# A change to a kernel

A Trainium2 kernel in Tile. Each change is traced through the code before it is run; then its result is given, and at the end why.

## The inputs

From the reference program:

~~~python
kernel_name = 'mk_perceiver_d2_seqx_r4_9baca3'
~~~

The reference program's inputs, by name, type and shape:

~~~text
x: float32 [1, 128, 256]
ctx_1024: float32 [1, 12544, 256]
mask_BxSxS2_bf1: bool [1, 128, 12544]
L0_xattn_Wq: float32 [256, 256]
L0_xattn_Wkv: float32 [256, 512]
L0_xattn_Wo: float32 [256, 256]
L0_attn_Wq: float32 [256, 768]
L0_attn_Wk: float32 [256, 768]
L0_attn_Wv: float32 [256, 1536]
L0_attn_Wg: float32 [256, 1536]
L0_attn_Wo: float32 [1536, 256]
L0_attn_conv_q: float32 [768, 4]
L0_attn_conv_k: float32 [768, 4]
L0_attn_conv_v: float32 [1536, 4]
L0_attn_Wgk: float32 [256, 12]
L0_attn_Wb: float32 [256, 12]
L0_attn_b_b: float32 [12]
L0_attn_A_log: float32 [12]
L0_attn_dt_bias: float32 [12]
L0_attn_g_norm_weight: float32 [128]
L0_ffn_router_w: float32 [8, 256]
L0_ffn_router_b: float32 [8]
L0_ffn_expert_w: float32 [8, 256, 256]
L0_ffn_expert_b: float32 [8, 256]
L1_xattn_Wq: float32 [256, 256]
L1_xattn_bq: float32 [256]
L1_xattn_Wk: float32 [256, 256]
L1_xattn_bk: float32 [256]
L1_xattn_Wv: float32 [256, 256]
L1_xattn_bv: float32 [256]
L1_attn_Wqkv: float32 [768, 256]
L1_attn_Wout: float32 [256, 256]
L1_attn_Wgate: float32 [256, 256]
L1_attn_bgate: float32 [256]
L1_attn_decay_param: float32 [16]
L1_ffn_Wg: float32 [256, 8]
L1_ffn_bg: float32 [8]
L1_ffn_We: float32 [8, 256, 256]
L1_ffn_be: float32 [8, 256]
~~~

## The kernel

This version passes the check below. Parts that the changes do not touch are left out, as marked.

~~~python
from contextlib import ExitStack
from itertools import chain
import numpy as np
import concourse.bass as bass
import concourse.tile as tile
from concourse import mybir
from concourse._compat import with_exitstack
from concourse.masks import make_identity
F32 = mybir.dt.float32
BF16 = mybir.dt.bfloat16
I32 = mybir.dt.int32
AF = mybir.ActivationFunctionType
ALU = mybir.AluOpType
AX = mybir.AxisListType
PSUM = bass.MemoryType.PSUM
PE = mybir.EngineType.PE
S = 128
D = 256
KC = D // 128
M = 12544
BLOCKS = [(r, min(512, M - r)) for r in range(0, M, 512)]
NB = len(BLOCKS)
EARLY = 18
NH = 12
DK, DV = 64, 128
NE = 8
BIG = 1e30
LIMIT = 1e15
LEVELS = (1, 2, 4, 8, 16, 32, 64)
ROW = {}
# ... lines 31 to 34 left out
):
    ROW[_name] = slice(_at, _at + _n)
    _at += _n
NROW = _at
COL_BQ, COL_BK, COL_BGATE, COL_DECAY, COL_CONV = 0, 8, 10, 12, 14
NCOL = COL_CONV + 24 * 4
def perceiver_kernel(tc: tile.TileContext, a: dict, out: bass.AP):
    nc = tc.nc
    with tc.tile_pool(name="top", bufs=1) as top:
        y = top.tile([S, D], F32, name="y_out")
        bad = top.tile([1, 1], I32, name="bad")
        network(tc, a, y, bad)
        again = nc.values_load(
            bad, min_val=0, max_val=1, skip_runtime_bounds_check_because="the result of a comparison"
        )
        with tc.If(again > 0):
            network(tc, a, y, None)
        nc.sync.dma_start(out, y)
@with_exitstack
def network(ctx: ExitStack, tc: tile.TileContext, a: dict, y_out, bad):
    nc = tc.nc
    const = ctx.enter_context(tc.tile_pool(name="const", bufs=1))
    act = ctx.enter_context(tc.tile_pool(name="act", bufs=2))
    small = ctx.enter_context(tc.tile_pool(name="small", bufs=3))
    ring = ctx.enter_context(tc.tile_pool(name="ring", bufs=4))
    ctxp = ctx.enter_context(tc.tile_pool(name="ctx", bufs=1))
    def weights(src, cols):
        t = ring.tile([128, 1536], F32, tag="w", name="w")
        n = src.shape[0] // 128
        v = t[:, : n * cols].rearrange("p (k n) -> p k n", k=n)
        nc.sync.dma_start(v, src.rearrange("(k p) n -> p k n", p=128))
        return v
    x = act.tile([S, D], F32, tag="x", name="x_in")
    nc.sync.dma_start(x, a["x"])
    row = const.tile([128, NROW], F32, name="row")
    nc.gpsimd.dma_start(row, a["row"].partition_broadcast(128))
    col = const.tile([128, NCOL], F32, name="col")
    nc.gpsimd.dma_start(col, a["col"])
    ident = const.tile([128, 128], F32, name="ident")
    make_identity(nc, ident)
    eps = const.tile([128, 2], F32, name="eps")
    nc.gpsimd.memset(eps[:, 0:1], 1e-5)
    nc.gpsimd.memset(eps[:, 1:2], 1e-6)
    places = [
        ctxp.tile([128, n // 128 * 272], F32, tag=f"ctx{b}", name=f"ctx{b}")
        for b, n in enumerate([BLOCKS[0][1]] + [n for _, n in BLOCKS])
    ]
    ctx_blocks = [
        places[b + 1][:, : KC * n].rearrange("p (k n) -> p k n", k=KC) for b, (_, n) in enumerate(BLOCKS)
    ]
# ... lines 85 to 87 left out
    ]
    def load_ctx(b):
        r, n = BLOCKS[b]
        nc.sync.dma_start(
            ctx_blocks[b], a["ctxT"][:, r : r + n].rearrange("(k p) n -> p k n", p=128)
        )
    def rsqrt(dst, src, bias, scale=1.0):
        nc.scalar.activation(dst, src, AF.Ln, bias=bias, scale=scale)
        nc.scalar.activation(dst, dst, AF.Exp, scale=-0.5)
    def layernorm(x, psum, tag):
        stats = small.tile([S, 6], F32, tag="ln_stats", name="ln_stats")
        nc.vector.bn_stats(stats, x)
        mv = small.tile([S, 2], F32, tag="ln_mv", name="ln_mv")
        nc.vector.bn_aggr(mv, stats)
        rstd = small.tile([S, 1], F32, tag="ln_rstd", name="ln_rstd")
        rsqrt(rstd, mv[:, 1:2], eps[:S, 0:1])
        h = act.tile([S, D], F32, tag="h", name="h", bufs=1)
        nc.vector.tensor_scalar(h, x, mv[:, 0:1], rstd, ALU.subtract, ALU.mult)
        hT = act.tile([128, KC, S], F32, tag="hT", name="hT", bufs=1)
        pt = psum.tile([128, 512], F32, tag=tag, name="ln_pt")
        for k in range(KC):
            nc.tensor.transpose(pt[:, k * S : (k + 1) * S], h[:, k * 128 : (k + 1) * 128], ident)
        nc.vector.tensor_copy(hT.rearrange("p k s -> p (k s)"), pt[:, : KC * S])
        return hT
    def xattn0(x, ahead):
        H, DH = 4, 64
        with (
            tc.tile_pool(name="x0_w", bufs=1) as wp,
            tc.tile_pool(name="x0_kv", bufs=2) as kvp,
            tc.tile_pool(name="x0_p", bufs=6) as pp,
            tc.tile_pool(name="x0_s", bufs=2) as sp,
            tc.tile_pool(name="x0_sc", bufs=2, space=PSUM) as ps_sc,
            tc.tile_pool(name="x0_mm", bufs=3, space=PSUM) as ps_mm,
            tc.tile_pool(name="x0_ot", bufs=1, space=PSUM) as ps_ot,
            tc.manual_schedule(engines={PE}),
        ):
            wkv = wp.tile([128, KC, 2 * D], F32, name="wkv")
            nc.sync.dma_start(wkv, a["L0_xattn_Wkv"].rearrange("(k p) n -> p k n", p=128))
            load_ctx(0)
            wq = wp.tile([128, KC, D], F32, name="wq")
            nc.sync.dma_start(wq, a["L0_xattn_Wq"].rearrange("(k p) n -> p k n", p=128))
            load_ctx(1)
            o = wp.tile([S, H, DH], F32, name="o")
            nc.gpsimd.memset(o, 0.0)
            l = wp.tile([S, H], F32, name="l")
            nc.gpsimd.memset(l, 0.0)
            m_old = sp.tile([S, H], F32, tag="m", name="m_init")
            nc.gpsimd.memset(m_old, -BIG)
            kTs, vs, pend, ots = {}, {}, {}, {}
            def keys(b, m):
                n = BLOCKS[b][1]
                if m == 0:
                    kTs[b] = kvp.tile([128, 2, 512], F32, tag="kT", name="kT")[:, :, :n]
                pk = ps_mm.tile([128, 512], F32, tag="mm", name="pk")
                for k in range(KC):
                    nc.tensor.matmul(
                        pk[:, :n], wkv[:, k, m * 128 : (m + 1) * 128], ctx_blocks[b][:, k, :],
                        start=(k == 0), stop=(k == KC - 1),
                    )
                nc.scalar.copy(kTs[b][:, m, :], pk[:, :n])
            def values(b, c0):
                if c0 == 0:
                    vs[b] = kvp.tile([128, 4, D], F32, tag="v", name="v")
                pv = ps_mm.tile([128, 2, D], F32, tag="mm", name="pv")
                for c in range(2):
                    rows = slice((c0 + c) * 128, (c0 + c + 1) * 128)
                    for k in range(KC):
                        nc.tensor.matmul(
                            pv[:, c, :], ctx_blocks[b][:, k, rows], wkv[:, k, D:],
                            start=(k == 0), stop=(k == KC - 1),
                        )
                nc.vector.tensor_copy(vs[b][:, c0 : c0 + 2, :], pv)
            def scores(b, m_old):
                r, n = BLOCKS[b]
                msk = sp.tile([S, 512], mybir.dt.uint8, tag="msk", name="msk", bufs=3)[:, :n]
                nc.sync.dma_start(msk, a["mask"][:, r : r + n])
                mb = sp.tile([S, 512], F32, tag="mb", name="mb")[:, :n]
                nc.gpsimd.tensor_scalar(mb, msk, BIG, BIG, ALU.mult, ALU.subtract)
                m_new = sp.tile([S, H], F32, tag="m", name="m_new")
                nm = sp.tile([S, H], F32, tag="nm", name="nm")
                rs = sp.tile([S, H], F32, tag="rs", name="rs")
                kT = kTs.pop(b)
                ps = []
                for m in range(2):
                    sc = ps_sc.tile([S, 2, 512], F32, tag="sc", name="sc")
                    for q in range(2):
                        rows = slice(q * DH, (q + 1) * DH)
                        nc.tensor.matmul(
                            sc[:, q, :n], qT[rows, m, :], kT[rows, m, :], start=True, stop=True
                        )
                    for q in range(2):
                        h = 2 * m + q
                        p = pp.tile([S, 512], F32, tag="p", name="p")[:, :n]
                        nc.vector.tensor_tensor_reduce(
                            out=p, in0=sc[:, q, :n], in1=mb, scale=1.0, scalar=m_old[:, h : h + 1],
                            op0=ALU.add, op1=ALU.max, accum_out=m_new[:, h : h + 1],
                        )
                        ps.append(p)
                nc.vector.tensor_scalar_mul(nm, m_new, -1.0)
                for h, p in enumerate(ps):
                    nc.scalar.activation(
                        p, p, AF.Exp, bias=nm[:, h : h + 1], accum_out=rs[:, h : h + 1]
                    )
                corr = sp.tile([S, H], F32, tag="corr", name="corr", bufs=4)
                nc.vector.tensor_add(corr, m_old, nm)
                nc.scalar.activation(corr, corr, AF.Exp)
                nc.vector.tensor_mul(l, l, corr)
                nc.vector.tensor_add(l, l, rs)
                pend[b] = (ps, [], corr)
                return m_new
            def turn(b, h):
                nch = BLOCKS[b][1] // 128
                p = pend[b][0][h]
                pt = ps_mm.tile([128, 4, S], F32, tag="mm", name="pt")
                for c in range(nch):
                    nc.tensor.transpose(pt[:, c, :], p[:, c * 128 : (c + 1) * 128], ident)
                pT = pp.tile([128, 4, S], F32, tag="pT", name="pT", bufs=4)
                if h % 2 == 0:
                    nc.vector.tensor_copy(pT[:, :nch, :], pt[:, :nch, :])
                else:
                    nc.scalar.copy(pT[:, :nch, :], pt[:, :nch, :])
                pend[b][1].append(pT)
            def weigh(b):
                nch = BLOCKS[b][1] // 128
                v, pTs = vs.pop(b), pend[b][1]
                ot = ps_ot.tile([128, 2, S], F32, tag="ot", name="ot")
                for m in range(2):
                    for c in range(nch):
                        for q in range(2):
                            h = 2 * m + q
                            nc.tensor.matmul(
                                ot[q * DH : (q + 1) * DH, m, :], v[:, c, h * DH : (h + 1) * DH],
                                pTs[h][:, c, :], start=(c == 0), stop=(c == nch - 1),
                            )
                oT = sp.tile([128, 2, S], F32, tag="oT", name="oT")
                nc.scalar.copy(oT, ot)
                ots[b] = oT
            def gather(b):
                oT, corr = ots.pop(b), pend.pop(b)[2]
                pt = ps_mm.tile([128, 512], F32, tag="mm", name="po")
                for m in range(2):
                    nc.tensor.transpose(pt[:, m * S : (m + 1) * S], oT[:, m, :], ident)
                nc.vector.tensor_mul(o, o, corr.unsqueeze(2).to_broadcast([S, H, DH]))
                nc.vector.tensor_add(o, o, pt[:, :D].rearrange("p (h d) -> p h d", h=H))
# ... lines 232 to 234 left out
            qT = wp.tile([128, 2, S], F32, name="qT")
            for m in range(2):
                pq = ps_mm.tile([128, 512], F32, tag="mm", name="pq")
                for k in range(KC):
                    nc.tensor.matmul(
                        pq[:, :S], wq[:, k, m * 128 : (m + 1) * 128], hT[:, k, :],
                        start=(k == 0), stop=(k == KC - 1),
                    )
                nc.scalar.mul(qT[:, m, :], pq[:, :S], DH**-0.5)
            wo = wp.tile([128, KC, D], F32, name="wo")
            for b in range(NB + 1):
                if b + 2 < NB:
                    load_ctx(b + 2)
                if b < NB:
                    m_old = scores(b, m_old)
                if b in ahead:
                    ahead[b]()
                if b == 1:
                    nc.sync.dma_start(wo, a["L0_xattn_Wo"].rearrange("(k p) n -> p k n", p=128))
                mine = []
                if b + 1 < NB:
                    mine += [(keys, b + 1, 0), (keys, b + 1, 1)]
                if b < NB:
                    mine += [(values, b, c0) for c0 in range(0, BLOCKS[b][1] // 128, 2)]
                for i in range(4):
                    if i < len(mine):
                        f, *args = mine[i]
                        f(*args)
                    if i == 0 and b >= 2:
                        gather(b - 2)
                    if b >= 1:
                        turn(b - 1, i)
                if b >= 1:
                    weigh(b - 1)
            gather(NB - 1)
            nc.vector.reciprocal(l, l)
            nc.vector.tensor_mul(o, o, l.unsqueeze(2).to_broadcast([S, H, DH]))
            of = o.rearrange("p h d -> p (h d)")
            oT = wp.tile([128, KC, S], F32, name="oTs")
            pt = ps_mm.tile([128, 512], F32, tag="mm", name="pot")
            for k in range(KC):
                nc.tensor.transpose(pt[:, k * S : (k + 1) * S], of[:, k * 128 : (k + 1) * 128], ident)
            nc.vector.tensor_copy(oT.rearrange("p k s -> p (k s)"), pt[:, : KC * S])
            po = ps_mm.tile([128, 512], F32, tag="mm", name="po")
            for k in range(KC):
                nc.tensor.matmul(po[:, :D], oT[:, k, :], wo[:, k, :], start=(k == 0), stop=(k == KC - 1))
            y = act.tile([S, D], F32, tag="x", name="x_xattn0")
            nc.vector.tensor_add(y, x, po[:, :D])
            return y
    def delta_net(x, wqkv, wg, wo):
        with (
            tc.tile_pool(name="gd_c", bufs=1) as cp,
            tc.tile_pool(name="gd_big", bufs=6) as bigp,
            tc.tile_pool(name="gd_g", bufs=6) as gp,
            tc.tile_pool(name="gd_ps", bufs=6, space=PSUM) as psp,
        ):
            def big(name):
                t = bigp.tile([128, NH * 128], F32, tag="big", name=name)
                return t.rearrange("p (h n) -> p h n", h=NH)
            def bank(name):
                t = psp.tile([128, 512], F32, tag="ps", name=name)
                return t.rearrange("p (h n) -> p h n", h=4)
            def group(name, n=S):
                return gp.tile([128, 4, S + 3], F32, tag="g", name=name)[:, :, :n]
            gm = cp.tile([128, 10, 128], F32, name="gm")
            nc.sync.dma_start(gm, a["gmask"])
            m_le, m_gt, ones64 = gm[:, 7, :], gm[:, 8, :], gm[:, 9, :]
            wgb = cp.tile([128, KC, 2 * NH], F32, name="wgb")
            nc.sync.dma_start(wgb, a["L0_attn_Wgb"].rearrange("(k p) n -> p k n", p=128))
            hT = layernorm(x, psp, "ps")
            pgb = psp.tile([128, 512], F32, tag="ps", name="pgb")
            for k in range(KC):
                nc.tensor.matmul(pgb[:, : 2 * NH], hT[:, k, :], wgb[:, k, :], start=(k == 0), stop=(k == KC - 1))
            z = cp.tile([S, NH], F32, name="z")
            nc.vector.tensor_add(z, pgb[:, :NH], row[:, ROW["dt_bias"]])
            beta = cp.tile([S, NH], F32, name="beta")
            nc.vector.tensor_add(beta, pgb[:, NH : 2 * NH], row[:, ROW["b_b"]])
            ea = cp.tile([S, NH], F32, name="ea")
            nc.scalar.activation(ea, row[:, ROW["A_log"]], AF.Exp)
            y = cp.tile([S, NH], F32, name="y")
            nc.vector.scalar_tensor_tensor(y, z, -1.0, z, ALU.mult, ALU.min)
            nc.scalar.activation(y, y, AF.Exp)
            w = cp.tile([S, NH], F32, name="w")
            nc.vector.tensor_scalar_add(w, y, 2.0)
            nc.vector.reciprocal(w, w)
            nc.vector.tensor_mul(w, w, y)
            w2 = cp.tile([S, NH], F32, name="w2")
            nc.vector.tensor_mul(w2, w, w)
            ser = cp.tile([S, NH], F32, name="ser")
# ... lines 324 to 329 left out
            gk = cp.tile([S, NH], F32, name="gk")
# ... lines 331 to 470 left out
            var = cp.tile([S, NH], F32, name="var")
# ... lines 472 to 484 left out
            px = psp.tile([128, 512], F32, tag="ps", name="pout")
            for h in range(NH):
                nc.tensor.matmul(px[:, :D], oT[:, h, :], wo[h // 6][:, h % 6, :], start=(h == 0), stop=(h == NH - 1))
            y = act.tile([S, D], F32, tag="x", name="x_delta")
            nc.vector.tensor_add(y, x, px[:, :D])
            return y
    def experts(x, wr, bias_row, we, be_src, top, y=None):
        with (
            tc.tile_pool(name="moe", bufs=1) as mp,
            tc.tile_pool(name="moe_ps", bufs=2, space=PSUM) as psp,
            tc.tile_pool(name="moe_y", bufs=4, space=PSUM) as psy,
        ):
            def vec(name, n=NE):
                return mp.tile([S, n], F32, tag=name, name=name)
            be = mp.tile([NE, D], F32, name="be")
            nc.sync.dma_start(be, be_src)
            hT = layernorm(x, psp, "ps")
            pl = psp.tile([128, 512], F32, tag="ps", name="pl")
# ... lines 503 to 505 left out
            for q in range(NE // 2):
                py = psy.tile([128, 2, D], F32, tag="y", name="py")
# ... lines 508 to 549 left out
            pw = psp.tile([128, 512], F32, tag="ps", name="pw")
            nc.tensor.transpose(pw[:NE, :S], w, ident)
            wT = mp.tile([NE, S], F32, name="wT")
            nc.vector.tensor_copy(wT, pw[:NE, :S])
            pb = psp.tile([128, 512], F32, tag="ps", name="pb")
            nc.tensor.matmul(pb[:, :D], wT, be, start=True, stop=True)
            if y is None:
                y = act.tile([S, D], F32, tag="x", name="x_moe")
# ... lines 558 to 563 left out
    dram = ctx.enter_context(tc.tile_pool(name="dram", bufs=1, space=bass.MemoryType.DRAM))
    kds = [dram.tile([D, n], F32, tag=f"kd{b}", name=f"kd{b}") for b, (_, n) in enumerate(BLOCKS)]
    def keys1(b, m, kp, psp, tag):
        n = BLOCKS[b][1]
        pk = psp.tile([128, 512], F32, tag=tag, name="pk")[:, :n]
# ... lines 569 to 575 left out
        kd = kp.tile([128, 512], F32, tag="kh", name="kh")[:, :n]
        nc.scalar.activation(kd, pk, AF.Identity, bias=col[:, COL_BK + m : COL_BK + m + 1])
        nc.sync.dma_start(kds[b][m * 128 : (m + 1) * 128, :], kd)
        yield
    def values1(b, psp, tag):
# ... lines 581 to 583 left out
        for c0 in range(0, n // 128, 2):
            pv = psp.tile([128, 2, D], F32, tag=tag, name="pv")
# ... lines 586 to 595 left out
    def load1(kss, b):
        n = BLOCKS[b][1]
        src = kds[b].rearrange("(m j p d) n -> j p d m n", m=2, j=4, p=2)
        for j in range(4):
            for p in range(2):
                nc.sync.dma_start(kss[b % 3][32 * j : 32 * j + 16, :, p, :n], src[j, p])
    def weigh1(x, qs, kss, cp, sp, psp, tag, loaded):
        H, DH, G = 16, 16, 4
        with (
            tc.tile_pool(name="x1_e", bufs=2) as ep,
            tc.tile_pool(name="x1_st", bufs=3, space=PSUM) as ps_st,
        ):
            xb = cp.tile([S, D], F32, name="xb")
            nc.vector.tensor_add(xb, x, row[:S, ROW["bv"]])
            zl = cp.tile([1, 128], BF16, name="zl")
            nc.gpsimd.memset(zl, 0.0)
            zr = cp.tile([1, 512], BF16, name="zr")
            nc.gpsimd.memset(zr, 0.0)
            ot = psp.tile([128, G, S], F32, tag=tag, name="ot")
            nc.tensor.matmul(ot.rearrange("p g s -> p (g s)"), zl, zr, start=True, stop=False)
            def scores(b, c):
                e = ep.tile([128, 4, G, S], F32, tag="e", name="e")
                st = [ps_st.tile([128, 2, G, S], F32, tag="st", name="st") for _ in range(2)]
                for g in range(G):
                    for j in range(4):
                        r = slice(32 * j, 32 * j + 32)
                        nc.tensor.matmul(
                            st[j // 2][:, j % 2, g, :],
                            kss[b % 3][r, g // 2, g % 2, c * 128 : (c + 1) * 128], qs[r, g, :],
                            start=True, stop=True,
                        )
                for i in range(2):
                    nc.scalar.activation(
                        e[:, 2 * i : 2 * i + 2].rearrange("p j g s -> p (j g s)"),
                        st[i].rearrange("p j g s -> p (j g s)"), AF.Exp,
                    )
                return e
            def attend(b, c, e, last):
                v = val_blocks[b]
                for g in range(G):
                    for j in range(4):
                        nc.tensor.matmul(
                            ot[32 * j : 32 * j + DH + 1, g, :],
                            v[:, c, 8 * (g // 2) + 2 * j + g % 2, :], e[:, j, g, :],
                            start=False, stop=(last and g == G - 1),
                        )
# ... lines 642 to 654 left out
            oT = cp.tile([128, G, S], F32, name="oTs")
            nc.scalar.copy(oT, ot)
            pt = psp.tile([128, 512], F32, tag=tag, name="pt")
# ... lines 658 to 660 left out
            total = sp.tile([S, G, 4], F32, tag="total", name="total")
            nc.vector.tensor_copy(total, pt4[:, :, :, DH])
            den = sp.tile([S, G, 4], F32, tag="den", name="den")
            nc.vector.reciprocal(den, total)
            y = act.tile([S, D], F32, tag="x", name="x_xattn1")
            yh = y.rearrange("s (m j p d) -> s m p j d", m=2, j=4, p=2)
            for g in range(G):
                nc.vector.tensor_mul(
                    yh[:, g // 2, g % 2], pt4[:, g, :, :DH],
                    den[:, g].unsqueeze(2).to_broadcast([S, 4, DH]),
                )
            nc.vector.tensor_add(y, y, xb)
            return y, total
    def strips1(cp):
        kss = []
        for n in range(3):
            t = cp.tile([128, 2, 2, 512], F32, name=f"ks{n}")
            nc.gpsimd.memset(t, 1.0)
            kss.append(t)
        return kss
    def queries1(hT, dst, w, cb, psp):
        for g in range(4):
            pq = psp.tile([128, 512], F32, tag="mm", name="pq")
            for k in range(KC):
                nc.tensor.matmul(
                    pq[:, :S], w[:, k, g * 128 : (g + 1) * 128], hT[:, k, :],
                    start=(k == 0), stop=(k == KC - 1),
                )
            nc.vector.tensor_scalar(
                dst[:, g, :], pq[:, :S], col[:, cb + g : cb + g + 1], 0.25, ALU.add, ALU.mult
            )
    def against(mx, qs, cp, psp):
        mpad = cp.tile([S, 2, 2, 4, 32], F32, name="mpad")
        nc.gpsimd.memset(mpad, 0.0)
        for m in range(2):
            for p in range(2):
                nc.vector.tensor_scalar_mul(
                    mpad[:, m, p, :, 16:17], mx[:, 8 * m + p : 8 * m + p + 7 : 2].unsqueeze(2), -1.0
                )
        pm = psp.tile([128, 512], F32, tag="mm", name="pm")
        for g in range(4):
            nc.tensor.transpose(
                pm[:, g * S : (g + 1) * S],
                mpad[:, g // 2, g % 2, :, :].rearrange("p j d -> p (j d)"), ident,
            )
        nc.vector.tensor_add(qs, qs, pm.rearrange("p (g s) -> p g s", g=4))
    def xattn1_first(x, wq, kp, psp, tag, rest):
        H, G = 16, 4
        with (
            tc.tile_pool(name="x1_c", bufs=1) as cp,
            tc.tile_pool(name="x1_s", bufs=2) as sp,
        ):
            qs = cp.tile([128, G, S], F32, name="qs")
            kss = strips1(cp)
            load1(kss, 0)
            load1(kss, 1)
            with (
                tc.tile_pool(name="x1_mm", bufs=2, space=PSUM) as ps_mm,
                tc.tile_pool(name="x1_sa", bufs=2, space=PSUM) as ps_sa,
            ):
                hT = layernorm(x, ps_mm, "mm")
                queries1(hT, qs, wq, COL_BQ + G, ps_mm)
                mx = sp.tile([S, H], F32, tag="mx", name="mx")
                mxh = mx.rearrange("s (m i q p) -> s i q m p", m=2, i=2, q=2)
                sa = [ps_sa.tile([S, 2, G, 128], F32, tag="sa", name="sa") for _ in range(2)]
                for g in range(G):
                    for j in range(4):
                        r = slice(32 * j, 32 * j + 32)
                        nc.tensor.matmul(
                            sa[j // 2][:, j % 2, g, :], qs[r, g, :], kss[0][r, g // 2, g % 2, :128],
                            start=True, stop=True,
                        )
                for i in range(2):
                    nc.vector.tensor_reduce(
                        mxh[:, i], sa[i].rearrange("s q (m p) n -> s q m p n", m=2), AX.X, ALU.max
                    )
                against(mx, qs, cp, ps_mm)
            rest()
            y, total = weigh1(x, qs, kss, cp, sp, psp, tag, 2)
            ok = sp.tile([S, H], F32, tag="ok", name="ok")
            nc.vector.tensor_scalar(ok, total.rearrange("s g j -> s (g j)"), LIMIT, None, ALU.is_lt)
            least = sp.tile([S, 1], F32, tag="least", name="least")
            nc.vector.tensor_reduce(least, ok, AX.X, ALU.min)
            pf = psp.tile([128, 512], F32, tag=tag, name="pf")
            nc.tensor.transpose(pf[:1, :S], least, ident)
            all_ok = sp.tile([1, 1], F32, tag="all_ok", name="all_ok")
            nc.vector.tensor_reduce(all_ok, pf[:1, :S], AX.X, ALU.min)
            nc.vector.tensor_scalar(bad, all_ok, 0.5, None, ALU.is_lt)
            return y
    def xattn1(x, wq):
        H, DH, G = 16, 16, 4
        with (
            tc.tile_pool(name="x1_c", bufs=1) as cp,
            tc.tile_pool(name="x1_s", bufs=2) as sp,
        ):
            qz = cp.tile([128, G, S], F32, name="qz")
            qs = cp.tile([128, G, S], F32, name="qs")
            mall = cp.tile([S, H, NB], F32, name="mall")
            kss = strips1(cp)
            with (
                tc.tile_pool(name="x1_k", bufs=3) as kp,
                tc.tile_pool(name="x1_sa", bufs=3, space=PSUM) as ps_sa,
                tc.tile_pool(name="x1_mm", bufs=2, space=PSUM) as ps_mm,
            ):
                hT = layernorm(x, ps_mm, "mm")
                for n, dst in enumerate((qz, qs)):
                    queries1(hT, dst, wq[n], COL_BQ + G * n, ps_mm)
                def fetch(b):
                    n = BLOCKS[b][1]
                    kd = kp.tile([128, KC, 512], F32, tag="kd", name="kd")[:, :, :n]
                    nc.sync.dma_start(kd, kds[b].rearrange("(m p) n -> p m n", p=128))
                    return kd
                def largest(b, kd, m, p):
                    n = BLOCKS[b][1]
                    sa = [ps_sa.tile([S, 2, 512], F32, tag="sa", name="sa") for _ in range(2)]
                    for j in range(4):
                        r = slice(32 * j, 32 * j + 32)
                        nc.tensor.matmul(
                            sa[j // 2][:, j % 2, :n], qz[r, 2 * m + p, :], kd[r, m, :],
                            start=True, stop=True,
                        )
                    for i in range(2):
                        h = 8 * m + 4 * i + p
                        nc.vector.tensor_reduce(
                            mall[:, h : h + 3 : 2, b], sa[i][:, :, :n], AX.X, ALU.max
                        )
                with tc.manual_schedule(engines={PE}):
# ... lines 788 to 801 left out
                mx = sp.tile([S, H], F32, tag="mx", name="mx")
                nc.vector.tensor_reduce(mx, mall, AX.X, ALU.max)
                against(mx, qs, cp, ps_mm)
            with tc.tile_pool(name="x1_ot", bufs=2, space=PSUM) as ps_ot:
                return weigh1(x, qs, kss, cp, sp, ps_ot, "ot", 0)[0]
    def decay_attention(x, wqkv, wgo):
        with (
            tc.tile_pool(name="da", bufs=1) as dp,
            tc.tile_pool(name="da_ps", bufs=1, space=PSUM) as psp,
        ):
            ones16 = dp.tile([128, 128], F32, name="ones16")
            nc.sync.dma_start(ones16, a["ones16"])
            decay = dp.tile([128, KC], F32, name="decay")
# ... lines 815 to 818 left out
            for n in range(3):
                pq = psp.tile([128, KC, S], F32, tag=f"pq{n}", name=f"pq{n}")
# ... lines 821 to 829 left out
            for n in range(2):
                t = dp.tile([128, KC, S], F32, name=f"phi{n}")
# ... lines 832 to 836 left out
            v = dp.tile([128, KC, S], F32, name="v")
            nc.scalar.copy(v, proj[2])
            kv = dp.tile([128, KC, S], F32, name="kv")
            nc.vector.tensor_mul(kv, k_, v)
            rkv = dp.tile([128, KC, S], F32, name="rkv")
            rks = dp.tile([128, KC, S], F32, name="rks")
# ... lines 843 to 848 left out
            pd = psp.tile([128, KC, S], F32, tag="pd", name="pd")
            nc.tensor.matmul(pd, ones16, rks, start=True, stop=True)
            den = dp.tile([128, KC, S], F32, name="den")
            nc.vector.tensor_scalar_max(den, pd, 1e-6)
            nc.vector.reciprocal(den, den)
            o = dp.tile([128, KC, S], F32, name="o")
            nc.vector.tensor_mul(o, rkv, den)
            gate = dp.tile([128, KC, S], F32, name="gate")
            pg = psp.tile([128, KC, S], F32, tag="pg", name="pg")
# ... lines 858 to 870 left out
            po = psp.tile([128, 512], F32, tag="po", name="po")
            for k in range(KC):
                nc.tensor.matmul(po[:, :D], o[:, k, :], wgo[:, k, D:], start=(k == 0), stop=(k == KC - 1))
            y = act.tile([S, D], F32, tag="x", name="x_decay")
            nc.vector.tensor_add(y, x, po[:, :D])
            return y
    gd = []
    ahead = {
        4 + 2 * n: lambda name=name, c=c: gd.append(weights(a[name][:, c : c + 768], 768))
        for n, (name, c) in enumerate(
            (name, c) for name in ("L0_attn_Wqk", "L0_attn_Wv") for c in (0, 768)
        )
    }
    wr = []
    for n, r in enumerate(("L0_ffn_router_w", "L1_ffn_Wg")):
        t = const.tile([128, KC, NE], F32, name=f"wr{n}")
        nc.gpsimd.dma_start(t, a[r].rearrange("(k p) n -> p k n", p=128))
        wr.append(t)
    wk1 = const.tile([128, KC, D], F32, name="wk1")
    nc.gpsimd.dma_start(wk1, a["L1_xattn_Wk"].rearrange("(k p) n -> p k n", p=128))
    wv1 = const.tile([128, KC, D], F32, name="wv1")
    nc.gpsimd.dma_start(wv1, a["L1_xattn_Wv"].rearrange("(k p) n -> p k n", p=128))
    x = xattn0(x, ahead)
    with (
        tc.tile_pool(name="k1", bufs=3) as kp,
        tc.tile_pool(name="k1_ps", bufs=2, space=PSUM) as psp,
    ):
        def make(blocks, vals):
            for b in blocks:
                for m in range(KC):
                    for _ in keys1(b, m, kp, psp, "pk"):
                        pass
                if vals:
                    for _ in values1(b, psp, "pk"):
                        pass
        wg_d = [weights(a["L0_attn_Wg"][:, n * 512 : (n + 1) * 512], 512) for n in range(3)]
        wo_d = [weights(a["L0_attn_Wo"][n * 768 : (n + 1) * 768], D) for n in range(2)]
        x = delta_net(x, gd, wg_d, wo_d)
        we0 = [weights(a["L0_ffn_expert_w"][:, n * 512 : (n + 1) * 512], 512) for n in range(NE // 2)]
        x = experts(x, wr[0], row[:, ROW["router_b"]], we0, a["L0_ffn_expert_b"], 1)
        if bad is not None:
            make(range(4), True)
            wq1 = weights(a["L1_xattn_Wq"][:, 512:], 512)
            x = xattn1_first(x, wq1, kp, psp, "pk", lambda: make(range(4, NB), True))
        else:
            make(range(EARLY), False)
    if bad is None:
        wq1 = [weights(a["L1_xattn_Wq"][:, n * 512 : (n + 1) * 512], 512) for n in range(2)]
        x = xattn1(x, wq1)
    wda = [weights(a["L1_attn_W"][:, : 3 * D], 3 * D), weights(a["L1_attn_W"][:, 3 * D :], 2 * D)]
    x = decay_attention(x, *wda)
    we1 = [weights(a["L1_ffn_We"][:, n * 512 : (n + 1) * 512], 512) for n in range(NE // 2)]
    experts(x, wr[1], row[:, ROW["bg"]], we1, a["L1_ffn_be"], 2, y_out)
def _shape_constants():
    i = np.arange(128)[:, None]
    t = np.arange(128)[None, :]
    masks = [(t // (2 * s) == i // (2 * s)) & (t // s % 2 == 1) & (i // s % 2 == 0) for s in LEVELS]
    masks += [i <= t, i > t, i // DK == t // DK]
    gmask = np.stack(masks, axis=1).astype(np.float32)
    return gmask, (i // 16 == t // 16).astype(np.float32)
def _pairs(w):
    w = w.reshape(*w.shape[:-1], 2, 4, 2, 16)
    out = np.zeros((*w.shape[:-4], 2, 2, 4, 2, 16), w.dtype)
    for p in range(2):
        out[..., :, p, :, p, :] = w[..., :, :, p, :]
    return out.reshape(*out.shape[:-5], 512)
def _strips(w):
    w = w.reshape(*w.shape[:-1], 2, 4, 2, 16)
    out = np.zeros((*w.shape[:-4], 2, 2, 4, 2, 16), w.dtype)
    for p in range(2):
        out[..., :, p, :, 0, :] = w[..., :, :, p, :]
    return out.reshape(*out.shape[:-5], 512)
def _laid_out(i):
    i = {k: np.asarray(v) for k, v in i.items()}
    f32 = np.float32
    gmask, ones16 = _shape_constants()
    row = np.zeros(NROW, f32)
    for name, v in (
        ("b_b", i["L0_attn_b_b"]), ("A_log", i["L0_attn_A_log"]), ("dt_bias", i["L0_attn_dt_bias"]),
        ("g_norm", i["L0_attn_g_norm_weight"]), ("router_b", i["L0_ffn_router_b"]),
        ("bg", i["L1_ffn_bg"]), ("bv", i["L1_xattn_bv"]), ("iota", np.arange(NE, dtype=f32)),
    ):
        row[ROW[name]] = v
    conv = np.concatenate([i["L0_attn_conv_q"], i["L0_attn_conv_k"], i["L0_attn_conv_v"]])
    col = np.concatenate(
        [
            _pairs(i["L1_xattn_bq"]).reshape(4, 128).T,
            _strips(i["L1_xattn_bq"]).reshape(4, 128).T,
            i["L1_xattn_bk"].reshape(2, 128).T,
            i["L1_attn_bgate"].reshape(2, 128).T,
            np.repeat(i["L1_attn_decay_param"], 16).reshape(2, 128).T,
            conv.reshape(24, 128, 4).transpose(1, 0, 2).reshape(128, 96),
        ],
        axis=1,
    )
    return {
        "x": i["x"][0],
        "ctxT": i["ctx_1024"][0].T,
        "mask": i["mask_BxSxS2_bf1"][0].view(np.uint8),
        "row": row,
        "col": col,
        "gmask": gmask,
        "ones16": ones16,
        "L0_xattn_Wq": i["L0_xattn_Wq"],
        "L0_xattn_Wkv": i["L0_xattn_Wkv"],
        "L0_xattn_Wo": i["L0_xattn_Wo"],
        "L0_attn_Wqk": np.concatenate([i["L0_attn_Wq"], i["L0_attn_Wk"]], axis=1),
        "L0_attn_Wv": i["L0_attn_Wv"],
        "L0_attn_Wg": i["L0_attn_Wg"],
        "L0_attn_Wo": i["L0_attn_Wo"],
        "L0_attn_Wgb": np.concatenate([i["L0_attn_Wgk"], i["L0_attn_Wb"]], axis=1),
        "L0_ffn_router_w": i["L0_ffn_router_w"].T,
        "L0_ffn_expert_w": i["L0_ffn_expert_w"].transpose(2, 0, 1).reshape(D, NE * D),
        "L0_ffn_expert_b": i["L0_ffn_expert_b"],
        "L1_xattn_Wq": np.concatenate([_pairs(i["L1_xattn_Wq"].T), _strips(i["L1_xattn_Wq"].T)], axis=1),
        "L1_xattn_Wk": i["L1_xattn_Wk"].T,
        "L1_xattn_Wv": i["L1_xattn_Wv"].T,
        "L1_attn_W": np.concatenate(
            [i["L1_attn_Wqkv"].T, i["L1_attn_Wgate"].T, i["L1_attn_Wout"].T], axis=1
        ),
        "L1_ffn_Wg": i["L1_ffn_Wg"],
        "L1_ffn_We": i["L1_ffn_We"].transpose(2, 0, 1).reshape(D, NE * D),
        "L1_ffn_be": i["L1_ffn_be"],
    }
def kernel(**inputs):
    import concourse.bacc as _bacc
    from concourse.bass_utils import run_bass_kernel_spmd as _run
    nc = _bacc.Bacc("TRN2", target_bir_lowering=False, num_devices=1)
    arrays, args = {}, {}
    for name, v in _laid_out(inputs).items():
        v = np.ascontiguousarray(v)
        arrays[f"in_{name}"] = v
        args[name] = nc.dram_tensor(
            f"in_{name}", v.shape, mybir.dt.from_np(v.dtype), kind="ExternalInput"
        ).ap()
    out = nc.dram_tensor("out_0", (S, D), F32, kind="ExternalOutput").ap()
    with tile.TileContext(nc) as tc:
        perceiver_kernel(tc, args, out)
    r = _run(nc, [arrays], core_ids=[0])
    return r.results[0]["out_0"].reshape(1, S, D)
~~~

## The check

Each version is built for the chip and then run in the instruction-level simulator with its race detector on. The run must end, and the outputs must be finite and agree with the reference within bounds. A version can fail by a data race, a semaphore race, a deadlock, NaN or inf, wrong values, a read of memory that it has not written, or a refusal by the build. The simulator fills memory that was never written with NaN and refuses most reads of bytes that still belong to an earlier tile. Tile gives a tile its slot at its first write; tiles of one tag take their slots in the order in which the code first writes them, while other ready work may be reordered; a deadlock over slots is found when the kernel is built. The race detector takes semaphore waits and drains, with what follows from them, as order. Queue order serves between TensorE's matmuls and transposes, except in the row-tile case below; on another engine it does not order a compute instruction's write after an earlier compute instruction's read, whatever the distance. It also counts as data races, when nothing orders them, two engines on one PSUM bank and 32-partition quadrant, reads included; two matmuls from different row tiles of one tiling mode into one bank and quadrant; and two Pool instructions in which different Q7 cores both read or both write the same 16 partitions, the cores being counted from each operand's start partition. A wait on an engine's compute instruction covers its earlier compute instructions. Most reads of SBUF or PSUM bytes last written under another tensor's name are refused, padding included.

## Change 1, to the kernel above

~~~diff
--- before.py
+++ after.py
@@ -9,6 +9,7 @@
 F32 = mybir.dt.float32
 BF16 = mybir.dt.bfloat16
 I32 = mybir.dt.int32
+U8 = mybir.dt.uint8
 AF = mybir.ActivationFunctionType
 ALU = mybir.AluOpType
 AX = mybir.AxisListType
@@ -159,7 +160,7 @@
                 nc.vector.tensor_copy(vs[b][:, c0 : c0 + 2, :], pv)
             def scores(b, m_old):
                 r, n = BLOCKS[b]
-                msk = sp.tile([S, 512], mybir.dt.uint8, tag="msk", name="msk", bufs=3)[:, :n]
+                msk = sp.tile([S, 512], U8, tag="msk", name="msk", bufs=3)[:, :n]
                 nc.sync.dma_start(msk, a["mask"][:, r : r + n])
                 mb = sp.tile([S, 512], F32, tag="mb", name="mb")[:, :n]
                 nc.gpsimd.tensor_scalar(mb, msk, BIG, BIG, ALU.mult, ALU.subtract)
@@ -275,6 +276,170 @@
             for k in range(KC):
                 nc.tensor.transpose(pt[:, k * S : (k + 1) * S], of[:, k * 128 : (k + 1) * 128], ident)
             nc.vector.tensor_copy(oT.rearrange("p k s -> p (k s)"), pt[:, : KC * S])
+            po = ps_mm.tile([128, 512], F32, tag="mm", name="po")
+            for k in range(KC):
+                nc.tensor.matmul(po[:, :D], oT[:, k, :], wo[:, k, :], start=(k == 0), stop=(k == KC - 1))
+            y = act.tile([S, D], F32, tag="x", name="x_xattn0")
+            nc.vector.tensor_add(y, x, po[:, :D])
+            return y
+    def xattn0_first(x, ahead, ok):
+        H, DH = 4, 64
+        with (
+            tc.tile_pool(name="x0_w", bufs=1) as wp,
+            tc.tile_pool(name="x0_kv", bufs=2) as kvp,
+            tc.tile_pool(name="x0_e", bufs=3) as ep,
+            tc.tile_pool(name="x0_s", bufs=2) as sp,
+            tc.tile_pool(name="x0_st", bufs=2, space=PSUM) as ps_st,
+            tc.tile_pool(name="x0_mm", bufs=3, space=PSUM) as ps_mm,
+            tc.tile_pool(name="x0_ot", bufs=1, space=PSUM) as ps_ot,
+            tc.manual_schedule(engines={PE}),
+        ):
+            wkv = wp.tile([128, KC, 2 * D], F32, name="wkv")
+            nc.sync.dma_start(wkv, a["L0_xattn_Wkv"].rearrange("(k p) n -> p k n", p=128))
+            load_ctx(0)
+            wq = weights(a["L0_xattn_Wq"], D)
+            m0 = sp.tile([S, 512], U8, tag="m0", name="m0", bufs=1)
+            nc.sync.dma_start(m0, a["mask"][:, :512])
+            load_ctx(1)
+            ones = wp.tile([128, 128], F32, name="ones")
+            nc.gpsimd.memset(ones, 1.0)
+            zl = wp.tile([1, 128], BF16, name="zl")
+            nc.gpsimd.memset(zl, 0.0)
+            zr = wp.tile([1, 256], BF16, name="zr")
+            nc.gpsimd.memset(zr, 0.0)
+            sums = wp.tile([128, 4, 2, S], F32, name="sums")
+            nc.gpsimd.memset(sums, 0.0)
+            nm = wp.tile([128, 4, S], F32, name="nm")
+            kTs, vs, es = {}, {}, {}
+            def keys(b):
+                n = BLOCKS[b][1]
+                kTs[b] = kvp.tile([128, 2, 512], F32, tag="kT", name="kT")[:, :, :n]
+                for m in range(2):
+                    pk = ps_mm.tile([128, 512], F32, tag="mm", name="pk")
+                    for k in range(KC):
+                        nc.tensor.matmul(
+                            pk[:, :n], wkv[:, k, m * 128 : (m + 1) * 128], ctx_blocks[b][:, k, :],
+                            start=(k == 0), stop=(k == KC - 1),
+                        )
+                    nc.scalar.copy(kTs[b][:, m, :], pk[:, :n])
+            def values(b):
+                vs[b] = kvp.tile([128, 4, D], F32, tag="v", name="v")
+                for c0 in range(0, BLOCKS[b][1] // 128, 2):
+                    pv = ps_mm.tile([128, 2, D], F32, tag="mm", name="pv")
+                    for c in range(2):
+                        rows = slice((c0 + c) * 128, (c0 + c + 1) * 128)
+                        for k in range(KC):
+                            nc.tensor.matmul(
+                                pv[:, c, :], ctx_blocks[b][:, k, rows], wkv[:, k, D:],
+                                start=(k == 0), stop=(k == KC - 1),
+                            )
+                    nc.scalar.copy(vs[b][:, c0 : c0 + 2, :], pv)
+            def scores(b):
+                r, n = BLOCKS[b]
+                msk = sp.tile([128, 512], U8, tag="msk", name="msk", bufs=3)[:, :n]
+                nc.sync.dma_start(msk, a["maskT"][:, r : r + n])
+                es[b] = []
+                for c0 in range(0, n // 128, 2):
+                    mb = sp.tile([128, 2, S], F32, tag="mb", name="mb")
+                    nc.gpsimd.tensor_scalar(
+                        mb, msk[:, c0 * 128 : (c0 + 2) * 128].rearrange("p (c s) -> p c s", c=2),
+                        BIG, BIG, ALU.mult, ALU.subtract,
+                    )
+                    shift = sp.tile([128, 4, 2, S], F32, tag="shift", name="shift")
+                    nc.gpsimd.tensor_add(
+                        shift, mb.unsqueeze(1).to_broadcast([128, 4, 2, S]),
+                        nm.unsqueeze(2).to_broadcast([128, 4, 2, S]),
+                    )
+                    st = ps_st.tile([128, 4, 2, S], F32, tag="st", name="st")
+                    for m in range(2):
+                        for c in range(2):
+                            for q in range(2):
+                                rows = slice(q * DH, (q + 1) * DH)
+                                nc.tensor.matmul(
+                                    st[:, 2 * q + m, c, :],
+                                    kTs[b][rows, m, (c0 + c) * 128 : (c0 + c + 1) * 128], qT[rows, m, :],
+                                    start=True, stop=True,
+                                )
+                    e = ep.tile([128, 4, 2, S], F32, tag="e", name="e")
+                    nc.vector.tensor_add(e, st, shift)
+                    nc.scalar.activation(e, e, AF.Exp)
+                    nc.vector.tensor_add(sums, sums, e)
+                    es[b].append(e)
+            def weigh(b, last):
+                v = vs.pop(b)
+                for i, e in enumerate(es.pop(b)):
+                    for m in range(2):
+                        for c in range(2):
+                            for q in range(2):
+                                h = 2 * m + q
+                                nc.tensor.matmul(
+                                    ot[q * DH : (q + 1) * DH, m, :],
+                                    v[:, 2 * i + c, h * DH : (h + 1) * DH], e[:, 2 * q + m, c, :],
+                                    start=False, stop=last and i == BLOCKS[b][1] // 256 - 1 and m == c == 1,
+                                )
+            keys(0)
+            hT = layernorm(x, ps_mm, "mm")
+            qT = wp.tile([128, 2, S], F32, name="qT")
+            for m in range(2):
+                pq = ps_mm.tile([128, 512], F32, tag="mm", name="pq")
+                for k in range(KC):
+                    nc.tensor.matmul(
+                        pq[:, :S], wq[:, k, m * 128 : (m + 1) * 128], hT[:, k, :],
+                        start=(k == 0), stop=(k == KC - 1),
+                    )
+                nc.scalar.mul(qT[:, m, :], pq[:, :S], DH**-0.5)
+            mb0 = sp.tile([S, 512], F32, tag="mb0", name="mb0", bufs=1)
+            nc.gpsimd.tensor_scalar(mb0, m0, BIG, BIG, ALU.mult, ALU.subtract)
+            mx = sp.tile([S, 4], F32, tag="mx", name="mx")
+            for m in range(2):
+                sc = ps_st.tile([S, 2, 512], F32, tag="st", name="sc")
+                for q in range(2):
+                    rows = slice(q * DH, (q + 1) * DH)
+                    nc.tensor.matmul(sc[:, q, :], qT[rows, m, :], kTs[0][rows, m, :], start=True, stop=True)
+                for q in range(2):
+                    t = sp.tile([S, 512], F32, tag="t", name="t", bufs=1)
+                    nc.vector.tensor_tensor_reduce(
+                        out=t, in0=sc[:, q, :], in1=mb0, scale=1.0, scalar=-BIG,
+                        op0=ALU.add, op1=ALU.max, accum_out=mx[:, 2 * q + m : 2 * q + m + 1],
+                    )
+            values(0)
+            keys(1)
+            diag = sp.tile([S, 4, S], F32, tag="diag", name="diag", bufs=1)
+            for i in range(4):
+                nc.vector.tensor_scalar(diag[:, i, :], ident, mx[:, i : i + 1], -1.0, ALU.mult, ALU.mult)
+            pn = ps_mm.tile([128, 4, S], F32, tag="mm", name="pn")
+            nc.tensor.matmul(pn, ones, diag, start=True, stop=True)
+            nc.vector.tensor_copy(nm, pn)
+            ot = ps_ot.tile([128, 2, S], F32, tag="ot", name="ot")
+            nc.tensor.matmul(ot.rearrange("p m s -> p (m s)"), zl, zr, start=True, stop=False)
+            for b in range(NB):
+                if b + 2 < NB:
+                    load_ctx(b + 2)
+                if b in ahead:
+                    ahead[b]()
+                if b > 1:
+                    keys(b)
+                if b > 0:
+                    values(b)
+                    weigh(b - 1, False)
+                scores(b)
+            weigh(NB - 1, True)
+            wo = weights(a["L0_xattn_Wo"], D)
+            pl = ps_mm.tile([128, 2, S], F32, tag="mm", name="pl")
+            for m in range(2):
+                for c in range(2):
+                    for q in range(2):
+                        nc.tensor.matmul(
+                            pl[q * DH : (q + 1) * DH, m, :], ones[:, :DH], sums[:, 2 * q + m, c, :],
+                            start=(c == 0), stop=(c == 1),
+                        )
+            low = wp.tile([128, 2, S], F32, name="low")
+            nc.vector.tensor_scalar(low, pl, LIMIT, None, ALU.is_lt)
+            nc.vector.tensor_reduce(ok, low.rearrange("p m s -> p (m s)"), AX.X, ALU.min)
+            rl = wp.tile([128, 2, S], F32, name="rl")
+            nc.vector.reciprocal(rl, pl)
+            oT = wp.tile([128, 2, S], F32, name="oT")
+            nc.vector.tensor_mul(oT, ot, rl)
             po = ps_mm.tile([128, 512], F32, tag="mm", name="po")
             for k in range(KC):
                 nc.tensor.matmul(po[:, :D], oT[:, k, :], wo[:, k, :], start=(k == 0), stop=(k == KC - 1))
@@ -704,7 +869,7 @@
                 mpad[:, g // 2, g % 2, :, :].rearrange("p j d -> p (j d)"), ident,
             )
         nc.vector.tensor_add(qs, qs, pm.rearrange("p (g s) -> p g s", g=4))
-    def xattn1_first(x, wq, kp, psp, tag, rest):
+    def xattn1_first(x, wq, kp, psp, tag, rest, ok0):
         H, G = 16, 4
         with (
             tc.tile_pool(name="x1_c", bufs=1) as cp,
@@ -741,6 +906,7 @@
             nc.vector.tensor_scalar(ok, total.rearrange("s g j -> s (g j)"), LIMIT, None, ALU.is_lt)
             least = sp.tile([S, 1], F32, tag="least", name="least")
             nc.vector.tensor_reduce(least, ok, AX.X, ALU.min)
+            nc.vector.tensor_tensor(least, least, ok0, ALU.min)
             pf = psp.tile([128, 512], F32, tag=tag, name="pf")
             nc.tensor.transpose(pf[:1, :S], least, ident)
             all_ok = sp.tile([1, 1], F32, tag="all_ok", name="all_ok")
@@ -890,7 +1056,11 @@
     nc.gpsimd.dma_start(wk1, a["L1_xattn_Wk"].rearrange("(k p) n -> p k n", p=128))
     wv1 = const.tile([128, KC, D], F32, name="wv1")
     nc.gpsimd.dma_start(wv1, a["L1_xattn_Wv"].rearrange("(k p) n -> p k n", p=128))
-    x = xattn0(x, ahead)
+    if bad is not None:
+        ok0 = const.tile([128, 1], F32, name="ok0")
+        x = xattn0_first(x, ahead, ok0)
+    else:
+        x = xattn0(x, ahead)
     with (
         tc.tile_pool(name="k1", bufs=3) as kp,
         tc.tile_pool(name="k1_ps", bufs=2, space=PSUM) as psp,
@@ -911,7 +1081,7 @@
         if bad is not None:
             make(range(4), True)
             wq1 = weights(a["L1_xattn_Wq"][:, 512:], 512)
-            x = xattn1_first(x, wq1, kp, psp, "pk", lambda: make(range(4, NB), True))
+            x = xattn1_first(x, wq1, kp, psp, "pk", lambda: make(range(4, NB), True), ok0)
         else:
             make(range(EARLY), False)
     if bad is None:
@@ -967,6 +1137,7 @@
         "x": i["x"][0],
         "ctxT": i["ctx_1024"][0].T,
         "mask": i["mask_BxSxS2_bf1"][0].view(np.uint8),
+        "maskT": i["mask_BxSxS2_bf1"][0].view(np.uint8).reshape(S, -1, 128).transpose(2, 1, 0).reshape(128, -1),
         "row": row,
         "col": col,
         "gmask": gmask,
~~~

### Trace

1. The diff, hunk by hunk.
 - `U8` names uint8, and the old `scores` uses it.
 - `xattn0_first` is added. PSUM pools are `x0_st` (2 x 4 KiB), `x0_mm` (3) and `x0_ot` (1). SBUF pools are `x0_w`, `x0_kv`, `x0_e` and `x0_s`. Both `wq` and `wo` now come from `weights(...)`, so from tag `w` of `ring` (bufs=4).
 - `xattn1_first` takes `ok0` and folds it into `least` by a min.
 - The caller makes `ok0` and picks `xattn0_first` when `bad is not None`.
 - `maskT` is added to the inputs.

2. PSUM space. `st` is [128,4,2,128] F32, which is 4096 B or two banks; two buffers take 4. `sc` shares the tag at the same size. `mm` takes 3 and `ot` 1 (1 KiB, padded). The sum is 8 of 8.

3. Row tiles in one bank? The score matmuls use K=64 rows 0-63 (q=0) and 64-127 (q=1). They write `st[:, 2 * q + m, c, :]`, where each first index spans 1024 B. Thus q=0 fills bytes 0-2047 and q=1 bytes 2048-4095, which are separate banks. `sc[:, q, :]` also gives each q its own bank. In `weigh`, K is 128 and q picks output partitions 0-63 or 64-127, so these are column tiles in different quadrants. The suspicion falls.

4. Accumulation in `ot`. One matmul of `zl` and `zr` with `start=True` covers all 128 partitions and 256 columns, clearing the bits and then setting them with zero data. Every later matmul uses `start=False` and so adds. The Trainium skill says that a matmul without `first_mm` adds where the bit is set. `pl` uses start at c=0 per (m,q). Its second start at m=1 clears bits of the m=0 columns, but that group's c=1 has already been issued (order m, c, q), so nothing is lost.

5. Head indices. `kTs` slot m, rows q*64, hold head 2m+q. `st`, `nm`, `mx` and `sums` use index 2q+m throughout, and `v` uses h=2m+q. `pl[q*DH.., m]` matches `ot[q*DH.., m]`. They agree.

6. Mask layout. `reshape(S,-1,128).transpose(2,1,0)` gives [key in chunk, chunk, query], so columns r to r+n cover chunks r/128 onward, 128 queries each. Block 24 has r=12288 and n=256, giving columns 12288-12543 and one c0 trip. In bounds.

7. Operands. GpSimd reads only `msk`, `mb` and `nm`, all in SBUF. `tensor_add(e, st, shift)` and `tensor_mul(oT, ot, rl)` have one PSUM input each. The broadcasts have three free dims. `ok` inside `xattn1_first` is local, while `ok0` is the [128,1] written by the `tensor_reduce` in `xattn0_first`, before its read.

8. SBUF in bytes per partition while `xattn0_first` runs.
 - `x0_w`: 4096+512+256+512+4096+2048+1024*4 = 15616.
 - `x0_kv` 16384; `x0_e` 12288.
 - `x0_s`: 512+1536+2048+8192+2048+64+2048+2048 = 18496.
 - `ctx` 25*4352+2176 = 110976; `ring` 4*6144 = 24576.
 - `const` about 7040 if the row is 444 wide, `act` 4096, `small` 288, `top` 1056.
 
 The total is 210816 against about 208 KiB. It fits by about 2 KiB on the printed lines.

9. Local slot rings on PE in code order. `kT` (2): `keys(2)` at b=2 needs block 0's slot, and its readers in `scores(0)` precede it. `v` (2): `values(2)` needs v0, read by `weigh(0)` at b=1. `e` (3): `scores(b)` makes two, after `weigh(b-1)` has consumed the previous two. `st` (2) is drained by `tensor_add` each time. None of these cycles.

10. The shared ring, tag `w`, four slots. Can every first write get a slot? The order of `weights` calls on the `bad is not None` pass is:
 - 1st: `wq`, before the loop.
 - 2nd to 5th: `ahead[4]`, `ahead[6]`, `ahead[8]`, `ahead[10]`, from `4 + 2 * n` for n=0..3, each appending to `gd`.
 - 6th: `wo = weights(a["L0_xattn_Wo"], D)` after `weigh(NB - 1, True)`.
 
 `wq` takes slot 0, and gd0, gd1, gd2 take slots 1-3. gd3 needs `wq` released; its readers are the `pq` matmuls before the loop, which depend only on `x` and weights, so gd3 gets slot 0. Now all four slots belong to gd0..gd3.

11. Who releases a gd slot? `gd` is handed only to `delta_net(x, gd, wg_d, wo_d)` as `wqkv`. Its reading lines are among those left out, but they come after the call begins, and a projection by `wqkv` multiplies the layernorm of `x`. That `x` is the `y` returned by `xattn0_first`: `tensor_add(y, x, po[:, :D])`, where `po` is the matmul of `oT` with `wo[:, k, :]`. So `wo` waits for gd0's slot, gd0 waits for its readers, those wait for `hT`, which waits for `x_xattn0`, which waits for `po`, which waits for `wo`.

12. Could anything break the cycle? In the old `xattn0`, `wo` and `wq` were `wp` tiles, so the ring held exactly the four gd tiles before `delta_net`; that is where the spare room went. Hoisting the `wo` load above gd would need first writes of one tag to swap, and they keep the code's order. Could gd be read without `x`? The readers are not printed, but even a weight-only matmul would have to be traced, and the ones that consume `wqkv` are projections of the normalised input. The size per gd tile is 2*768=1536 columns, a whole slot.

13. Remaining places. With `nm = -max` over block 0, a row whose first 512 keys are all masked would give inf; it depends on the data. `tensor_tensor(least, least, ok0, ALU.min)` is in place over one column, and the tile framework orders it after the `tensor_reduce`. The old `xattn0` in the If branch keeps its own `wq` and `wo`.

14. Weighing. Bank, index, mask and space checks close; the space margin is thin. The cycle over the `w` slots holds on every schedule and should be met when slots are allotted at build, before any value is computed. The forecast is a deadlock, with `wo` as the sixth tile of a four-slot ring whose occupants need its result.

Verdict before the run: it deadlocks (chance of passing: 4 in 100).

### Result

The version deadlocked.

~~~text
DeadlockException: Deadlock detected!
Tile w_2091 (needed by I-2092, InstDMACopy from kernel.py::66) is waiting for a slot of tag 'w' (without tag= or offset=, a tile's tag is its name) of pool 'ring' (bufs=4); all of that tag's slots are held by w_526, w_678, w_830, w_982.
Tile pv_3092 (needed by I-3093, InstMatmult from kernel.py::754) is waiting for a slot of tag 'pk' of pool 'k1_ps' (bufs=2); all of that tag's slots are held by pk_3079, pk_3085.
If the tiles on a line above must be live at the same time, raise bufs= for their tag or give some of them another tag.
  line 1178, in kernel: with tile.TileContext(nc) as tc:
~~~

## Trying a fix

Step 11 found this cycle: `w_2091` is `wo`, and `w_526`, `w_678`, `w_830` and `w_982` are the four `gd` tiles. The `pv_3092` line, behind `pk_3079` and `pk_3085`, is likely downstream. `wo` needs a place outside `ring`; the spent `diag` slot costs no bytes.

~~~diff
--- before.py
+++ after.py
@@ -425,5 +425,6 @@
                 scores(b)
             weigh(NB - 1, True)
-            wo = weights(a["L0_xattn_Wo"], D)
+            wo = sp.tile([128, KC, D], F32, tag="diag", name="wo", bufs=1)
+            nc.sync.dma_start(wo, a["L0_xattn_Wo"].rearrange("(k p) n -> p k n", p=128))
             pl = ps_mm.tile([128, 2, S], F32, tag="mm", name="pl")
             for m in range(2):
~~~

`diag` is last read by the `pn` matmul before the loop, so `wo` gets its slot without waiting on `delta_net`. Both tiles take 2048 bytes per partition and the load fills all of them, so step 8's total stays. In `ring`, `gd` can finish after `wq` is released. The unprinted lines and faults that the build stop hid, such as a race or wrong values, remain the risk. Chance of passing: 84 in 100.

The patched version passed the check.

The pass confirms that, once `wo` is out of `ring`, the build finds no deadlock and the outputs agree; the patched version was not run on a chip. The patch cures the fault for the check. It gives up little: the load of `wo` must follow the `pn` matmul that reads `diag`. That `pv_3092` was downstream remains likely: both lines went at once. That the four `gd` tiles stay held until `delta_net` has its `x` rests partly on left-out readers.

## Why change 1 failed

Tiles of one tag are first written in code order, so a tile whose result the slot holders need must not come behind them in a full tag. Before the change, `wo` was a `wp` tile with a place of its own. Its load in `xattn0` therefore never competed with the `gd` tiles, and those could stay live until `delta_net` had read them.

On a chip. The build stops while the instructions are being ordered, so no program exists and nothing reaches a chip.

The trace in hindsight. Steps 10 to 12 decided it. The readers of `wqkv` are left out, so step 11 rests on the call and on inference there.

Step 7 has a false sentence: "GpSimd reads only `msk`, `mb` and `nm`, all in SBUF." It also reads `m0`, in `nc.gpsimd.tensor_scalar(mb0, m0, BIG, BIG, ALU.mult, ALU.subtract)`. `m0` is in SBUF too, so the forecast is not touched.

Step 9 says that "`scores(b)` makes two" `e` tiles. The last block has n=256 and makes one, which only eases the count. Its sentence that `st` is drained by `tensor_add` each time passes over the two `sc` tiles of that tag, which `tensor_tensor_reduce` reads before the loop; no cycle comes of that.

Step 8's total rests on an estimated `const` size, since lines defining `NROW` are left out; the patched version leaves that total as it was. The inf of step 13 also needs a later key of that row that is not masked; where all are masked, `mb` and `nm` cancel. The pass does not show whether the data-dependent fallback of step 13 was taken.

To carry over. When a change moves a tile into a shared tag, list every first write of that tag in code order and check for each that a slot comes free without the result of that tile or of a later one.
